# Regrouping the Vector engine's top-4 expert accumulation in the shared-expert phase: two token tiles advance together, spread over the first four steps of the shared loop

A Trainium2 kernel in raw Bass, reviewed for correctness before it was run.

## The reference

~~~python
import numpy as np
import jax
import jax.numpy as jnp
def _softmax(x, axis=-1):
    return jax.nn.softmax(x, axis=axis)
def _gelu(x):
    return jax.nn.gelu(x, approximate=True)
def _silu(x):
    return jax.nn.silu(x)
def _sigmoid(x):
    return jax.nn.sigmoid(x)
def _layernorm(x, axis=-1, eps=1e-05):
    m = jnp.mean(x, axis=axis, keepdims=True)
    v = jnp.var(x, axis=axis, keepdims=True)
    return (x - m) / jnp.sqrt(v + eps)
def _scatter_add(tgt, idx, src, axis=0):
    return tgt.at[idx].add(src)
def _segment_sum(src, seg, n):
    return jax.ops.segment_sum(src, seg, n)
kernel_name = 'mk_prb_d1_jaxref_r8_7db5b9'
def setup_inputs(seed: int=0):
    np.random.seed(seed)
    _w = jnp.asarray
    def _L0_attn_setup():
        import jax, jax.numpy as jnp
        import numpy as np
        HIDDEN = 256
        HEADS = 16
        HEAD_DIM = HIDDEN // HEADS
        KV_DIM = 128
        SLOPE = 0.0625
        def alibi_bias(seq_len):
            i = jnp.arange(seq_len)[:, None]
            j = jnp.arange(seq_len)[None, :]
            return jnp.where(j <= i, -SLOPE * (i - j).astype(jnp.float32), -jnp.inf)
        key = jax.random.key(seed)
        ks = jax.random.split(key, 6)
        B, S = (2, 256)
        s = 0.02
        return {'hidden_states': jax.random.normal(ks[0], (B, S, HIDDEN), jnp.float32), 'w_dkv': jax.random.normal(ks[1], (KV_DIM, HIDDEN), jnp.float32) * s, 'w_q': jax.random.normal(ks[2], (HIDDEN, HIDDEN), jnp.float32) * s, 'w_uk': jax.random.normal(ks[3], (HIDDEN, KV_DIM), jnp.float32) * s, 'w_uv': jax.random.normal(ks[4], (HIDDEN, KV_DIM), jnp.float32) * s, 'w_o': jax.random.normal(ks[5], (HIDDEN, HIDDEN), jnp.float32) * s}
    _L0_attn_in = _L0_attn_setup()
    def _L0_ffn_setup():
        import jax, jax.numpy as jnp
        import numpy as np
        B, S, H = (4, 128, 256)
        E, K, I, SI = (16, 4, 176, 704)
        def _silu_mul(gu, inter):
            return jax.nn.silu(gu[:, :inter]) * gu[:, inter:]
        key = jax.random.key(seed)
        ks = jax.random.split(key, 7)
        s = 0.02
        return {'hidden_states': jax.random.normal(ks[0], (B, S, H), jnp.float32), 'gate_w': jax.random.normal(ks[1], (E, H), jnp.float32) * s, 'expert_gate_up': jax.random.normal(ks[2], (E, 2 * I, H), jnp.float32) * s, 'expert_down': jax.random.normal(ks[3], (E, H, I), jnp.float32) * s, 'shared_gate_up': jax.random.normal(ks[4], (2 * SI, H), jnp.float32) * s, 'shared_down': jax.random.normal(ks[5], (H, SI), jnp.float32) * s, 'shared_gate_vec': jax.random.normal(ks[6], (1, H), jnp.float32) * s}
    _L0_ffn_in = _L0_ffn_setup()
    _d = {'L0_attn_hidden_states': _L0_attn_in['hidden_states'], 'L0_attn_w_dkv': _L0_attn_in['w_dkv'], 'L0_attn_w_q': _L0_attn_in['w_q'], 'L0_attn_w_uk': _L0_attn_in['w_uk'], 'L0_attn_w_uv': _L0_attn_in['w_uv'], 'L0_attn_w_o': _L0_attn_in['w_o'], 'L0_ffn_gate_w': _L0_ffn_in['gate_w'], 'L0_ffn_expert_gate_up': _L0_ffn_in['expert_gate_up'], 'L0_ffn_expert_down': _L0_ffn_in['expert_down'], 'L0_ffn_shared_gate_up': _L0_ffn_in['shared_gate_up'], 'L0_ffn_shared_down': _L0_ffn_in['shared_down'], 'L0_ffn_shared_gate_vec': _L0_ffn_in['shared_gate_vec']}
    _x0 = _d['L0_attn_hidden_states']
    _d['L0_attn_hidden_states'] = jax.random.normal(jax.random.fold_in(jax.random.key(seed), 1), (16, 256, 256), dtype=_x0.dtype)
    del _x0
    return _d
def reference(L0_attn_hidden_states, L0_attn_w_dkv, L0_attn_w_q, L0_attn_w_uk, L0_attn_w_uv, L0_attn_w_o, L0_ffn_gate_w, L0_ffn_expert_gate_up, L0_ffn_expert_down, L0_ffn_shared_gate_up, L0_ffn_shared_down, L0_ffn_shared_gate_vec):
    def _L0_attn_ref(hidden_states, w_dkv, w_q, w_uk, w_uv, w_o):
        import jax, jax.numpy as jnp
        import numpy as np
        HIDDEN = 256
        HEADS = 16
        HEAD_DIM = HIDDEN // HEADS
        KV_DIM = 128
        SLOPE = 0.0625
        def alibi_bias(seq_len):
            i = jnp.arange(seq_len)[:, None]
            j = jnp.arange(seq_len)[None, :]
            return jnp.where(j <= i, -SLOPE * (i - j).astype(jnp.float32), -jnp.inf)
        B, S, _ = hidden_states.shape
        scale = HEAD_DIM ** (-0.5)
        c_kv = hidden_states @ w_dkv.T
        q = (hidden_states @ w_q.T).reshape(B, S, HEADS, HEAD_DIM)
        k = (c_kv @ w_uk.T).reshape(B, S, HEADS, HEAD_DIM)
        v = (c_kv @ w_uv.T).reshape(B, S, HEADS, HEAD_DIM)
        scores = jnp.einsum('bqhd,bkhd->bhqk', q, k) * scale
        scores = scores + alibi_bias(S)[None, None]
        attn = jax.nn.softmax(scores, axis=-1)
        out = jnp.einsum('bhqk,bkhd->bqhd', attn, v).reshape(B, S, HIDDEN)
        return out @ w_o.T
    def _L0_ffn_ref(hidden_states, gate_w, expert_gate_up, expert_down, shared_gate_up, shared_down, shared_gate_vec):
        import jax, jax.numpy as jnp
        import numpy as np
        B, S, H = (4, 128, 256)
        E, K, I, SI = (16, 4, 176, 704)
        def _silu_mul(gu, inter):
            return jax.nn.silu(gu[:, :inter]) * gu[:, inter:]
        orig_shape = hidden_states.shape
        x = hidden_states.reshape(-1, H)
        router_logits = x @ gate_w.T
        routing_probs = jax.nn.softmax(router_logits.astype(jnp.float32), axis=-1)
        topk_w, topk_idx = jax.lax.top_k(routing_probs, K)
        topk_w = topk_w / topk_w.sum(axis=-1, keepdims=True)
        topk_w = topk_w.astype(x.dtype)
        combine = (jax.nn.one_hot(topk_idx, E, dtype=x.dtype) * topk_w[..., None]).sum(1)
        shared = _silu_mul(x @ shared_gate_up.T, SI) @ shared_down.T
        shared = shared * jax.nn.sigmoid(x @ shared_gate_vec.T)
        def step(acc, ew):
            w_gu, w_d, cw = ew
            h = _silu_mul(x @ w_gu.T, I)
            return (acc + h @ w_d.T * cw[:, None], None)
        acc0 = jnp.zeros_like(x)
        sparse, _ = jax.lax.scan(step, acc0, (expert_gate_up, expert_down, combine.T))
        return (shared + sparse).reshape(orig_shape)
    x = L0_attn_hidden_states
    xn = _layernorm(x, axis=-1)
    x = x + _L0_attn_ref(xn, L0_attn_w_dkv, L0_attn_w_q, L0_attn_w_uk, L0_attn_w_uv, L0_attn_w_o) + _L0_ffn_ref(xn, L0_ffn_gate_w, L0_ffn_expert_gate_up, L0_ffn_expert_down, L0_ffn_shared_gate_up, L0_ffn_shared_down, L0_ffn_shared_gate_vec)
    return x
_drawn_inputs = setup_inputs
def setup_inputs(seed=0):
    import zlib
    import numpy as np
    out = dict(_drawn_inputs(seed))
    spreads = {}
    factors = {'L0_attn_w_dkv': 8.0,
     'L0_attn_w_q': 8.0,
     'L0_attn_w_uk': 8.0,
     'L0_attn_w_uv': 8.0,
     'L0_attn_w_o': 8.0,
     'L0_ffn_gate_w': 8.0,
     'L0_ffn_expert_gate_up': 7.942,
     'L0_ffn_expert_down': 7.922,
     'L0_ffn_shared_gate_up': 3.994,
     'L0_ffn_shared_down': 3.982,
     'L0_ffn_shared_gate_vec': 8.0}
    for name, (base, spread) in spreads.items():
        noise = np.random.default_rng([zlib.crc32(name.encode()), seed]).standard_normal(out[name].shape)
        drawn = base * np.exp(spread * noise) if base else spread * noise
        out[name] = jnp.asarray(drawn.astype(out[name].dtype))
    for name, factor in factors.items():
        out[name] = (out[name] * factor).astype(out[name].dtype)
    return out
~~~

## The kernel before

This version passed the check below.

Parts that the change does not touch are left out, as marked.

~~~python
from contextlib import ExitStack
import numpy as np
import concourse.bass as bass
from concourse import mybir
F32 = mybir.dt.float32
F16 = mybir.dt.float16
BF16 = mybir.dt.bfloat16
U32 = mybir.dt.uint32
I32 = mybir.dt.int32
ALU = mybir.AluOpType
ACT = mybir.ActivationFunctionType
AX_X = mybir.AxisListType.X
P = 128
B, S, H = 16, 256, 256
TOK = B * S
HEADS, HD, KV = 16, 16, 128
E, TOPK, I, SI = 16, 4, 176, 704
KC = H // P
GT = 512
NG = TOK // GT
TT = GT // P
BG = GT // S
NF = -(-SI // P)
TILES = TOK // P
SLOT_TILES = (TOK * TOPK + E * (P - 1)) // P
PRE = 1
U = 4
SLOT_TILES = -(-SLOT_TILES // U) * U
NR = E + 1
EPS = 1e-5
NEWTON = 4
LN_STEPS = 4 + 3 * NEWTON
GU = 2 * I
EW = KC * GU + 2 * H
HALF = P // 2
assert P < I <= P + HALF and SI == (NF - 1) * P + HALF
FW = 2 * KC * P + H
W_F = E * EW
W_Q = W_F + NF * FW
W_DKV = W_Q + KC * H
W_UKV = W_DKV + KC * KV
W_O = W_UKV + 2 * H
W_R = W_O + KC * H
RPAD = 32
W_ALL = W_R + KC * RPAD
CH = 2 * FW
SMALL = [(W_ALL - CH, CH), (W_Q, W_ALL - CH - W_Q)]
SHARED = [(c, CH) for c in range(W_F, W_Q, CH)]
assert NF % 2 == 0 and EW <= CH and len(SMALL) == 2 and E == 2 * NG
XS, WS = 16.0, 256.0
XW = XS * WS
QS = 4.0
SC = QS * QS * HD ** 0.5
PS = 1024.0
SLOPE = 0.0625
NEG = -(2.0 ** 100)
UNITS = 12
QT = S // P
BANK_S, BANK_T, BANK_O, BANK_X = (0, 1, 2), (3, 4), 5, (6, 7)
LAG_T, LAG_LO, LAG_V = 2, 3, 4
def unit(u):
    if u < 4:
        return 0, [2 * (4 * (u // 2) + j) + u % 2 for j in range(4)], 1
    u -= 4
    return 1, [2 * (2 * (u // 2) + j) + u % 2 for j in range(2)], 2
def lagged(n, s, lag):
    if isinstance(n, int) and (n * UNITS + s - lag < 0 or n * UNITS + s - lag >= B * UNITS):
        return None
    return (s - lag) % UNITS
def build(nc, x, wall, ident, mask, auxq, auxk, iota, tri, tids, jrow, out):
    x_v = x.rearrange("(g t p) h -> g p t h", p=P, t=TT)
    xb_v = x.rearrange("(n t p) h -> n p t h", p=P, t=QT)
    out_v = out.rearrange("(g t p) h -> g p t h", p=P, t=TT)
    xn_d = nc.dram_tensor("xn_d", (TOK, H), F32, kind="Internal").ap()
    xn_v = xn_d.rearrange("(g t p) h -> g p t h", p=P, t=TT)
    base_d = nc.dram_tensor("base_d", (B, P, QT * H), F32, kind="Internal").ap()
    ids_d = nc.dram_tensor("ids_d", (P * SLOT_TILES, 1), I32, kind="Internal").ap()
    y_d = nc.dram_tensor("y_d", (SLOT_TILES * P, H), F32, kind="Internal").ap()
    with ExitStack() as ctx:
        def sb(name, shape, dt=F32):
            return ctx.enter_context(nc.sbuf_tensor(name, shape, dt))
        def sem(name):
            return ctx.enter_context(nc.semaphore(name))
        bank = [ctx.enter_context(nc.psum_tensor(f"bank{i}", [P, 512], F32)) for i in range(8)]
        bank16 = [b[:, :].bitcast(F16) for b in bank]
        whi = sb("whi", [P, W_ALL], F16)
        wlo = sb("wlo", [P, W_ALL], F16)
        xhi = sb("xhi", [P, KC, TOK], F16)
        xlo = sb("xlo", [P, KC, TOK], F16)
        idf = sb("idf", [P, P])
        idh = sb("idh", [P, P], F16)
        idb = sb("idb", [P, P], BF16)
        maskb = sb("maskb", [P, P], BF16)
        trih = sb("trih", [P, P], F16)
# ... lines 95 to 97 left out
        tid = sb("tid", [P, TILES], I32)
        cw4 = sb("cw4", [P, TILES, TOPK])
        sgate = sb("sgate", [P, TILES])
        slot = sb("slot", [P, TILES * TOPK], I32)
# ... lines 102 to 106 left out
        def view(at, shape, dt=F32):
            n = int(np.prod(shape))
            n32 = n if dt in (F32, I32, U32) else n // 2
            v = arena[:, at:at + n32]
            if dt != F32:
                v = v.bitcast(dt)
            names = "abcd"[:len(shape)]
            if len(shape) > 1:
                v = v.rearrange(f"p ({' '.join(names)}) -> p {' '.join(names)}", **dict(zip(names[1:], shape[1:])))
            return v, at + n32
        xin, a = view(0, [TT, H])
        xn, a = view(a, [TT, H])
        stage0, a = view(a, [CH])
        stage1, a = view(a, [CH])
        stage = [stage0, stage1]
        stats, a = view(a, [TT, 6])
# ... lines 123 to 180 left out
        baser, a = view(0, [TT, H])
        yout, a = view(a, [TT, H])
        yg, a = view(a, [TT, TOPK, H])
        idy, a = view(a, [TT, TOPK], I32)
        sgs, a = view(a, [2, GT])
        hf, a = view(a, [2, GT])
        hhi, a = view(a, [2, GT], F16)
        hlo, a = view(a, [2, GT], F16)
        acc, a = view(a, [TT, 2, H])
        const_in = sem("const_in")
        w_in = [sem(f"w_in{i}") for i in range(2)]
# ... lines 192 to 278 left out
        def cols(off, n, m):
            return whi[:, off + n * m:off + (n + 1) * m], wlo[:, off + n * m:off + (n + 1) * m]
        def link(eng, sem_, base_, ins, n):
            ins.then_inc(sem_, 1)
            eng.wait_ge(sem_, base_ + n)
        def attention(eng, step, extra, drain):
# ... lines 285 to 317 left out
        def _(sp):
# ... lines 319 to 323 left out
            for dst, src in ((idf[:, :], ident), (maskf[:, :], mask), (iot[:, :], iota), (trif[:, :], tri),
                             (aux[:, 0], auxq), (aux[:, 1], auxk), (tid[:, :], tids), (jr[0:1, :], jrow)):
                sp.dma_start(dst, src).then_inc(const_in, 16)
            for n, (c, m) in enumerate(SMALL):
                sp.dma_start(stage[n][:, 0:m], wall[:, c:c + m]).then_inc(w_in[n], 16)
            sp.wait_ge(small_done, 2)
            def expert_weights(g):
                for u in range(2):
                    sp.wait_ge(wlo_done, 2 * g + u + 1)
                    sp.dma_start(stage[u][:, 0:EW], wall[:, bass.ds((2 * g + u) * EW, EW)]).then_inc(w_in[u], 16)
            with sp.Fori(0, NG - 1) as g:
                expert_weights(g)
# ... lines 336 to 338 left out
            expert_weights(NG - 1)
            sp.wait_ge(xn_done, NG * TT)
            sp.dma_start(xn_v[NG - 1], xn).then_inc(xs_done, 16)
            for n, (c, m) in enumerate(SHARED):
                sp.wait_ge(wlo_done, n + 1 + E)
                sp.dma_start(stage[n % 2][:, 0:m], wall[:, c:c + m]).then_inc(w_in[n % 2], 16)
            sp.wait_ge(zero_done, 1)
            sp.dma_start(ids_d.rearrange("(p j) a -> p (j a)", p=P), ids[:, :]).then_inc(zero_done, 16)
            sp.wait_ge(xs_done, 16 * NG + 16)
            sp.wait_ge(place_done, 2)
            sp.dma_start(xres, xb_v[0]).then_inc(xres_in, 16)
# ... lines 350 to 363 left out
            with sp.Fori(0, NG - 1) as g:
                sp.wait_ge(d_used, g * TT + 8)
                sp.dma_start(baser_v, base_v[g + 1]).then_inc(base_in, 16)
                sp.wait_ge(tok_done, g * TT + 8)
                sp.dma_start(out_v[g], yout).then_inc(out_done, 16)
            sp.wait_ge(tok_done, NG * TT + 4)
            sp.dma_start(out_v[NG - 1], yout).then_inc(out_done, 16)
            sp.wait_ge(out_done, 16 * NG + 16)
        @block.gpsimd
        def _(pool):
# ... lines 374 to 384 left out
            for n, (c, m) in enumerate(SHARED):
                weights_lo(n + 3 + E, n % 2, slice(c, c + m), m)
            pool.wait_ge(wlo_done, 2 + E + len(SHARED))
            nc.gpsimd.tensor_copy(whi[HALF:, W_Q - H:W_Q], wlo[HALF:, W_Q - H:W_Q]).then_inc(pair_done, 1)
            pool.wait_ge(pair_done, E + 1)
            pool.wait_ge(place_done, 2)
            pool.wait_ge(zero_done, 17)
            def scatter(i):
                for u in range(2):
# ... lines 394 to 396 left out
                    nc.gpsimd.tensor_copy(idp[:, u, 0:TOPK], place[:, bass.ds(t * TOPK, TOPK)])
                    nc.gpsimd.tensor_copy(idp[:, u, TOPK:TOPK + 1], tid[:, bass.ds(t, 1)]).then_inc(copy_done[u], 1)
                    pool.wait_ge(zero_done, 17)
                    pool.wait_ge(copy_done[u], i)
# ... lines 401 to 407 left out
            while width > 1:
                width //= 2
                pool.wait_ge(te_step, E.bit_length() - width.bit_length())
                nc.gpsimd.tensor_tensor(ge[0:1, :, 0:width], ge[0:1, :, 0:width], ge[0:1, :, width:2 * width],
                                        ALU.add).then_inc(te_step, 1)
            pool.wait_ge(te_step, E.bit_length())
            nc.gpsimd.tensor_scalar(texp[:, :], ge[0:1, :, 0], float(EW), float(-EW), ALU.mult, ALU.add).then_inc(te_step, 1)
            pool.wait_ge(te_step, E.bit_length() + 1)
            for i in range(2):
                pool.wait_ge(scat[i], 64 * TILES // 2)
            nc.gpsimd.dma_start(ids[:, :], ids_d.rearrange("(p j) a -> p (j a)", p=P)).then_inc(ids_in, 16)
            pool.wait_ge(ids_in, 16)
            pool.wait_ge(xs_done, 16 * NG + 16)
            with pool.Fori(0, SLOT_TILES // U) as i:
                for u in range(U):
                    pool.wait_ge(tx_ps, i * U + u + 1)
                    nc.gpsimd.tensor_copy(idc[:, u:u + 1], ids[:, bass.ds(i * U + u, 1)]).then_inc(idc_done, 1)
                    pool.wait_ge(zero_done, 17)
                    pool.wait_ge(idc_done, i * U + u + 1)
                    nc.gpsimd.indirect_dma_start(xg[:, u], None, xn_d,
                                                 bass.IndirectOffsetOnAxis(idc[:, u:u + 1], 0)).then_inc(xg_in[u], 16)
            for u in range(U):
                pool.wait_ge(ys_done[u], 16 * SLOT_TILES // U + 16)
            with pool.Fori(0, NG) as g:
                for t in range(TT):
                    pool.wait_ge(tok_done, g * TT + t + 1)
                    nc.gpsimd.tensor_copy(idy[:, t], slot[:, bass.ds((g * TT + t) * TOPK, TOPK)]).then_inc(idy_done, 1)
                    pool.wait_ge(zero_done, 17)
                    pool.wait_ge(idy_done, g * TT + t + 1)
                    for k in range(TOPK):
                        nc.gpsimd.indirect_dma_start(yg[:, t, k], None, y_d,
                                                     bass.IndirectOffsetOnAxis(idy[:, t, k:k + 1], 0)).then_inc(yg_in[t], 16)
        @block.scalar
        def _(act):
# ... lines 442 to 455 left out
            for n, (c, m) in enumerate(SHARED):
                if n == 1:
                    act.wait_ge(top_done, NG)
                    nc.scalar.activation(e4, d4, ACT.Exp, scale=1.0 / XW)
                    nc.scalar.activation(tz, zs[:, :, 0], ACT.Tanh, scale=0.5 / XW).then_inc(e4_done, 1)
# ... lines 461 to 528 left out
            with act.Fori(0, NG) as g:
                for f in range(NF):
                    act.wait_ge(g_ps, g * NF + f + 1)
                    rows = slice(0, P if f < NF - 1 else HALF)
                    nc.scalar.activation(sgs[rows, f % 2], bank[2 * (f % 2)][rows, :], ACT.Silu, scale=1.0 / XW)\
                      .then_inc(silu_done, 1)
                    act.wait_ge(f_done, g * NF + f + 3)
                    if f == NF - 1:
                        nc.scalar.activation(hhi[HALF:, f % 2], hf[rows, f % 2], ACT.Copy)
                    nc.scalar.activation(hhi[rows, f % 2], hf[rows, f % 2], ACT.Copy).then_inc(fhi_done, 1)
        @block.vector
        def _(dve):
            V = nc.vector
            def norm(g):
# ... lines 543 to 552 left out
                n = 1
                def step(ins):
                    nonlocal n
                    n += 1
# ... lines 557 to 566 left out
                for t in range(TT):
                    V.tensor_scalar(xn[:, t], xin[:, t], mv[:, t, 0:1], rstd[:, t:t + 1],
                                    ALU.subtract, ALU.mult).then_inc(xn_done, 1)
            STEPS = 4
            def top(g):
                dve.wait_ge(rt_ps, g + 1)
                n = 0
                def step(ins):
                    nonlocal n
                    n += 1
# ... lines 577 to 600 left out
            def rows_turned_lo(g):
                for c in range(KC):
                    dve.wait_ge(xhi_done, g * KC + c + 1)
                    V.scalar_tensor_tensor(xlo[:, c, bass.ds(g * GT, GT)], bank[c][:, :], XS, xhi[:, c, bass.ds(g * GT, GT)],
                                           ALU.mult, ALU.subtract).then_inc(xlo_done, 1)
            norm(0)
            dve.wait_ge(const_in, 16 * 8)
# ... lines 608 to 615 left out
            V.memset(hx[:, :, I:2 * P], 0.0)
            for n, (c, m) in enumerate(SMALL):
                dve.wait_ge(whi_done, n + 1)
                V.scalar_tensor_tensor(wlo[:, c:c + m], stage[n][:, 0:m], WS, whi[:, c:c + m], ALU.mult, ALU.subtract)\
                 .then_inc(small_done, 1)
            with dve.Fori(0, NG - 1) as g:
                rows_turned_lo(g)
                norm(g + 1)
                top(g)
            rows_turned_lo(NG - 1)
            top(NG - 1)
            done = 0
            def step(ins):
                nonlocal done
                done += 1
                link(dve, pl_step, 0, ins, done)
            dve.wait_ge(top_done, NG)
            mskf = msk.rearrange("p t e -> p (t e)")
            src = 0
            with nc.allow_low_precision("counts up to 32"):
                step(V.tensor_copy(pre[:, 0, E:], mskf))
                for d in (1, 2, 4, 8, 16):
                    n = d * E
                    V.tensor_copy(pre[:, 1 - src, 0:n + E], pre[:, src, 0:n + E])
                    ins = V.tensor_tensor(pre[:, 1 - src, n + E:], pre[:, src, n + E:], pre[:, src, E:-n], ALU.add)
                    src = 1 - src
                    if d < TILES // 2:
                        step(ins)
                ins.then_inc(pre_done, 1)
            assert src == PRE
            dve.wait_ge(e4_done, 1)
            step(V.tensor_reduce(s4, e4, AX_X, ALU.add))
            step(V.reciprocal(r4, s4))
            V.tensor_tensor(cw4[:, :, :], e4, r4.rearrange("p (t a) -> p t a", a=1).broadcast_to([P, TILES, TOPK]), ALU.mult)
            V.tensor_scalar(sgate[:, :], tz, 1.0, 0.5 / XW, ALU.add, ALU.mult)
            dve.wait_ge(pos_ps, 1)
            step(V.tensor_scalar(nti, bank[1][:, 0:E], float(P - 1), None, ALU.add))
            step(V.tensor_scalar(nth, nti, P.bit_length() - 1, None, ALU.logical_shift_right))
            a_, b_ = scan0, scan1
            step(V.tensor_copy(a_[:, E:2 * E], nth))
            for d in (1, 2, 4, 8):
                step(V.tensor_tensor(b_[:, E:2 * E], a_[:, E:2 * E], a_[:, E - d:2 * E - d], ALU.add))
                a_, b_ = b_, a_
            first = a_[:, E - 1:2 * E - 1]
            V.tensor_copy(firsts[0:1], first[0:1])
            step(V.scalar_tensor_tensor(slf, first.rearrange("p (a e) -> p a e", a=1).broadcast_to([P, TILES, E]), float(P),
                                        bank[0][:, :].rearrange("p (t e) -> p t e", e=E), ALU.mult, ALU.add))
            step(V.tensor_tensor(prod.rearrange("p t (e k) -> p t e k", k=TOPK).rearrange("p t e k -> p (t e) k"),
                                 eq.rearrange("p t e k -> p (t e) k"),
                                 slf.rearrange("p t (e a) -> p (t e) a", a=1).broadcast_to([P, TILES * E, TOPK]), ALU.mult))
            step(V.tensor_reduce(slk.rearrange("p (t k) -> p t k", k=TOPK),
                                 prod.rearrange("p t (e k) -> p t k e", k=TOPK), AX_X, ALU.add))
            step(V.tensor_copy(slot[:, :], slk))
            step(V.tensor_scalar(ti, slot[:, :], P - 1, None, ALU.bitwise_and))
            step(V.tensor_copy(pf, ti))
            step(V.tensor_scalar(ti, slot[:, :], P.bit_length() - 1, None, ALU.logical_shift_right))
            step(V.tensor_copy(slk, ti))
            V.scalar_tensor_tensor(place[:, :], pf, float(SLOT_TILES), slk, ALU.mult, ALU.add).then_inc(place_done, 1)
            dve.wait_ge(place_done, 1)
            dve.wait_ge(xs_done, 16 * NG + 16)
            dve.wait_ge(wlo_done, 2 + E + len(SHARED))
            V.memset(vs[:, :, :, HD:HD + 1], 1.0)
            V.memset(qs[:, :, :, 48:64], 0.0)
# ... lines 679 to 684 left out
            def tile_out(n, qt, half):
                dve.wait_ge(pv_ps, n * UNITS + (12 if qt else 4))
                o = bank[BANK_O][:, :].rearrange("p (h c) -> p h c", h=HEADS)
                V.reciprocal(rrec[:, qt].rearrange("p (h a) -> p h a", a=1), o[:, :, HD:HD + 1]).then_inc(rrec_done, 1)
                dve.wait_ge(rrec_done, n * QT + qt + 1)
                V.tensor_tensor(onat[:, half, qt].rearrange("p (h d) -> p h d", d=HD), o[:, :, 0:HD],
                                rrec[:, qt].rearrange("p (h a) -> p h a", a=1).broadcast_to([P, HEADS, HD]),
                                ALU.mult).then_inc(o_used, 1)
            def row_max(n, u):
                qt, heads, nk = unit(u)
                dve.wait_ge(s_ps, n * UNITS + u + 1)
                V.tensor_reduce(nmax[:, u % 3, 0:len(heads)],
                                bank[BANK_S[u % 3]][:, :].rearrange("p (h k) -> p h k", k=nk * P),
                                AX_X, ALU.max, negate=True).then_inc(max_done, 1)
            def bias(n, u):
                heads = unit(u)[1]
                dve.wait_ge(max_done, n * UNITS + u + 1)
                V.tensor_scalar(nbias[:, u % 3, 0:len(heads)], nmax[:, u % 3, 0:len(heads)], 1.0 / SC, None,
                                ALU.mult).then_inc(bias_done, 1)
            def extra(n, s, half):
                m = n + 1
                here = not isinstance(n, int) or n < B - 1
                before = not isinstance(n, int) or n > 0
                to = 1 - half
                if s == 0 and here:
                    dve.wait_ge(chi_done, m + 1)
                    V.scalar_tensor_tensor(clo, bank[BANK_X[1]][:, 0:S], XS / XW, chi, ALU.mult, ALU.subtract)\
                     .then_inc(clo_done, 1)
                if s == 1 and here:
                    dve.wait_ge(qhi_done, m + 1)
                    qv = qs.rearrange("p t h d -> p (t h) d")
                    V.scalar_tensor_tensor(qv[:, :, HD:2 * HD], bank[BANK_X[0]][:, :].rearrange("p (h d) -> p h d", d=HD),
                                           QS / XW, qv[:, :, 0:HD], ALU.mult, ALU.subtract).then_inc(qlo_done, 1)
                if s in (3, 4) and here:
                    t = s - 3
                    x_ = bank[BANK_X[1 - t]]
                    dve.wait_ge(kvhi_done, m * QT + t + 1)
                    V.scalar_tensor_tensor(ks[:, t, :, 2 * HD:3 * HD], x_[:, 0:H].rearrange("p (h d) -> p h d", d=HD),
                                           QS / XW, ks[:, t, :, 0:HD], ALU.mult, ALU.subtract)
                    v = vs[:, to * QT + t]
                    V.scalar_tensor_tensor(v[:, :, HD + 2:2 * HD + 2], x_[:, H:2 * H].rearrange("p (h d) -> p h d", d=HD),
                                           XS / XW, v[:, :, 0:HD], ALU.mult, ALU.subtract).then_inc(kvlo_done, 1)
                if s in (6, 10) and here:
                    t = (s - 6) // 4
                    dve.wait_ge(kT_ps, m * QT + t + 1)
                    V.tensor_copy(kT[:, :, to * S + t * P:to * S + (t + 1) * P],
                                  bank16[BANK_X[0]].rearrange("p (c q) -> p c q", c=8)).then_inc(kT_done, 1)
                if s == 5 and before:
                    dve.wait_ge(ohi_done, n)
                    V.scalar_tensor_tensor(olo.rearrange("p c q -> p (c q)"), bank[BANK_X[1]][:, :], 1.0,
                                           ohi.rearrange("p c q -> p (c q)"), ALU.mult, ALU.subtract).then_inc(olo_done, 1)
                if s == 8 and before:
                    dve.wait_ge(xres_in, n * 16)
                    dve.wait_ge(bs_done, n * 16)
                    dve.wait_ge(wo_ps, n)
                    V.scalar_tensor_tensor(base.rearrange("p t h -> p (t h)"), bank[BANK_X[0]][:, :], 1.0 / XW,
                                           xres.rearrange("p t h -> p (t h)"), ALU.mult, ALU.add).then_inc(base_done, 1)
            def step(n, s, half, extra):
                if lagged(n, s, 0) is not None:
# ... lines 744 to 748 left out
                if lagged(n, s, LAG_LO) is not None:
                    dve.wait_ge(pthi_done, n * UNITS + s - LAG_LO + 1)
                    V.scalar_tensor_tensor(ptlo[:, (s - LAG_LO) % 4], bank[BANK_T[(s - LAG_LO) % 2]][:, :], PS,
                                           pthi[:, (s - LAG_LO) % 4], ALU.mult, ALU.subtract).then_inc(ptlo_done, 1)
                v = lagged(n, s, LAG_V)
                if v == 3:
                    tile_out(n, 0, half)
                if v == 11:
                    tile_out(n - 1, 1, 1 - half)
                if s and s not in (7, 11):
                    extra(n, s - 1, half)
            V.tensor_tensor(ge[0:1], jr[0:1, :].rearrange("p (j a) -> p j a", a=1).broadcast_to([1, SLOT_TILES, E]),
                            firsts[0:1].rearrange("p (a e) -> p a e", a=1).broadcast_to([1, SLOT_TILES, E]),
                            ALU.is_ge).then_inc(te_step, 1)
            attention(dve, step, extra, LAG_V)
            def rows_lo(n, u):
                dve.wait_ge(xgh_done, n + 1)
                V.scalar_tensor_tensor(xgl[:, u % 2], bank[u % 2][:, 0:2 * P], XS, xgh[:, u % 2], ALU.mult,
                                       ALU.subtract).then_inc(xgl_done, 1)
            def inner(n, u):
                dve.wait_ge(sg_done, n + 1)
                V.scalar_tensor_tensor(hx[:, u % 2, 0:I], bank[2 + u % 2][:, I:2 * I], XS / XW, sg[:, u % 2],
                                       ALU.mult, ALU.mult)
                V.scalar_tensor_tensor(hx[:, u % 2, P + HALF:I + HALF], bank[2 + u % 2][:, I + P:2 * I], XS / XW,
                                       sg[:, u % 2, P:I], ALU.mult, ALU.mult).then_inc(h_done, 1)
            def inner_lo(n, u):
                dve.wait_ge(hth_done, n + 1)
                V.scalar_tensor_tensor(htl[:, u % 2], bank[4 + u % 2][:, 0:2 * P], 1.0, hth[:, u % 2], ALU.mult,
                                       ALU.subtract).then_inc(htl_done, 1)
            def rows_out(n, u, rounds):
                if u % 2 == 0:
                    return
                dve.wait_ge(y_ps, n + 1)
                dve.wait_ge(ys_done[u], rounds * 16 + 16)
                V.tensor_scalar(yb[:, u], bank[7][:, 0:H], 1.0 / XW, None, ALU.mult).then_inc(y_done[1], 1)
            expert_rounds(dve, (rows_lo, inner, inner_lo, rows_out))
            def shared_inner(g, f):
                dve.wait_ge(silu_done, g * NF + f + 1)
                if f < NF - 1:
                    dve.wait_ge(u_ps, g * (NF - 1) + f + 1)
                    rows, up = slice(0, P), bank[2 * (f % 2) + 1][:, :]
                else:
                    rows, up = slice(0, HALF), bank[2 * (f % 2)][HALF:, :]
                V.scalar_tensor_tensor(hf[rows, f % 2], up, XS / XW, sgs[rows, f % 2],
                                       ALU.mult, ALU.mult).then_inc(f_done, 1)
                dve.wait_ge(fhi_done, g * NF + f + 1)
                V.tensor_tensor(hlo[rows, f % 2], hf[rows, f % 2], hhi[rows, f % 2], ALU.subtract).then_inc(flo_done, 1)
            def shared_out(g):
                dve.wait_ge(base_in, g * 16 + 16)
                dve.wait_ge(d_ps, g * NF + NF)
                for t in range(TT):
                    V.scalar_tensor_tensor(acc[:, t, 0], bank[4 + t // 2][:, (t % 2) * H:(t % 2 + 1) * H],
                                           sgate[:, bass.ds(g * TT + t, 1)], baser[:, t], ALU.mult,
                                           ALU.add).then_inc(d_used, 1)
            def expert_sum(g, t):
                tk = g * TT + t
                if t == 0:
                    dve.wait_ge(out_done, g * 16 + 16)
                dve.wait_ge(yg_in[t], g * 64 + 64)
                dve.wait_ge(d_used, tk + 5)
                for k in range(TOPK):
                    if k:
                        dve.wait_ge(acc_done, (TOPK - 1) * tk + k)
                    dst = yout[:, t] if k == TOPK - 1 else acc[:, t, (k + 1) % 2]
                    ins = V.scalar_tensor_tensor(dst, yg[:, t, k], cw4[:, bass.ds(tk, 1), k].rearrange("p a -> p a"),
                                                 acc[:, t, k % 2], ALU.mult, ALU.add)
                    ins.then_inc(tok_done if k == TOPK - 1 else acc_done, 1)
            for f in range(NF):
                shared_inner(0, f)
            with dve.Fori(1, NG) as g:
                shared_out(g - 1)
                for f in range(NF):
                    shared_inner(g, f)
                    if f < TT:
                        expert_sum(g - 1, f)
            shared_out(NG - 1)
            for t in range(TT):
                expert_sum(NG - 1, t)
        @block.tensor
        def _(pe):
            mm = nc.tensor.matmul
            def three(dst, pairs, start=True, stop=True, **more):
                n = 0
                for (lh, ll), (rh, rl) in pairs:
                    for a, b in ((lh, rh), (lh, rl), (ll, rh)):
                        last = mm(dst, a, b, start=start and n == 0, stop=stop and n == 3 * len(pairs) - 1, **more)
                        n += 1
                return last
            pe.wait_ge(prep, 1)
            pe.wait_ge(small_done, 2)
            with pe.Fori(0, NG) as g:
                pe.wait_ge(xn_done, g * TT + TT)
                for c in range(KC):
                    for t in range(TT):
                        last = nc.tensor.transpose(bank[c][:, t * P:(t + 1) * P], xn[:, t, c * P:(c + 1) * P], idf[:, :])
                    last.then_inc(xt_ps, 1)
                pe.wait_ge(xhi_done, g * KC + KC)
                pe.wait_ge(xlo_done, g * KC + KC)
                for t in range(TT):
                    ts = bass.ds(g * GT + t * P, P)
                    last = three(bank[2][:, t * RPAD:t * RPAD + NR],
                                 [((xhi[:, k, ts], xlo[:, k, ts]), [w[:, 0:NR] for w in cols(W_R, k, RPAD)]) for k in range(KC)])
                last.then_inc(rt_ps, 1)
            pe.wait_ge(pre_done, 1)
            mm(bank[0][:, :], onesh[:, :], pre[:, PRE, 0:TILES * E], start=True, stop=False)
            mm(bank[0][:, :], trih[:, :], msk.rearrange("p t e -> p (t e)"), start=False, stop=True)
            mm(bank[1][:, 0:E], onesh[:, :], pre[:, PRE, TILES * E:], start=True, stop=True).then_inc(pos_ps, 1)
            pe.wait_ge(aux_done, 1)
            def scores(n, u, half):
                qt, heads, nk = unit(u)
                dst = bank[BANK_S[u % 3]][:, :].rearrange("p (h k) -> p h k", k=nk * P)
                if u == 0:
                    pe.wait_ge(qT_done, n * QT + QT)
                    pe.wait_ge(kT_done, n * QT + QT)
                if not isinstance(n, int) or n * UNITS + u >= 3:
                    pe.wait_ge(exp_done, n * UNITS + u - 2)
                b0 = half * S
                for j, h in enumerate(heads):
                    r = 64 * (h % 2)
                    last = mm(dst[:, j], qT[r:r + 64, h // 2, b0 + qt * P:b0 + (qt + 1) * P],
                              kT[r:r + 64, h // 2, b0:b0 + nk * P],
                              start=j == 0, stop=False, skip_group_check=True)
                last = mm(dst[:, :, (nk - 1) * P:nk * P], idb[:, :],
                          maskb[:, :].rearrange("p (a k) -> p a k", a=1).broadcast_to([P, len(heads), P]),
                          start=False, stop=True, skip_group_check=True)
                last.then_inc(s_ps, 1)
# ... lines 875 to 897 left out
            def extra(n, s, half):
                m = n + 1
                here = not isinstance(n, int) or n < B - 1
                before = not isinstance(n, int) or n > 0
                if s == 0 and here:
                    ts = bass.ds(m * S, S)
                    three(bank[BANK_X[1]][:, 0:S],
                          [(cols(W_DKV, k, KV), (xhi[:, k, ts], xlo[:, k, ts])) for k in range(KC)]).then_inc(c_ps, 1)
                if s == 1 and here:
                    for t in range(QT):
                        ts = bass.ds(m * S + t * P, P)
                        last = three(bank[BANK_X[0]][:, t * H:(t + 1) * H],
                                     [((xhi[:, k, ts], xlo[:, k, ts]), cols(W_Q, k, H)) for k in range(KC)])
                    last.then_inc(q_ps, 1)
                if s in (3, 4) and here:
                    t = s - 3
                    pe.wait_ge(clo_done, m + 1)
# ... lines 915 to 917 left out
                    three(bank[BANK_X[1 - t]][:, :], [((chi[:, ts], clo[:, ts]), cols(W_UKV, 0, 2 * H))]).then_inc(kv_ps, 1)
                if s in (7, 9) and here:
                    t = (s - 7) // 2
                    if t:
# ... lines 922 to 927 left out
                    last.then_inc(qT_ps, 1)
                if s in (6, 10) and here:
                    t = (s - 6) // 4
                    if not t:
                        pe.wait_ge(kvlo_done, m * QT + 2)
                    elif before:
                        pe.wait_ge(base_done, n)
                    else:
                        pe.wait_ge(kT_done, m * QT + 1)
                    for c in range(8):
                        last = nc.tensor.transpose(bank16[BANK_X[0]][:, c * P:(c + 1) * P],
                                                   ks[:, t, 2 * c:2 * c + 2].rearrange("p h d -> p (h d)"), idh[:, :])
                    last.then_inc(kT_ps, 1)
                if s == 5 and before:
                    pe.wait_ge(o_used, n * QT + 1)
                    if here:
# ... lines 944 to 948 left out
                    last.then_inc(oT_ps, 1)
                if s == 8 and before:
                    pe.wait_ge(olo_done, n)
                    if here:
# ... lines 953 to 958 left out
            def step(n, s, half, extra):
# ... lines 960 to 964 left out
                if v is not None:
                    values(n, s, v, half if s >= LAG_V else 1 - half)
                extra(n, s, half)
            attention(pe, step, extra, LAG_V)
            pe.wait_ge(wlo_done, 2 + E + len(SHARED))
            pe.wait_ge(base_done, B)
            pe.wait_ge(pair_done, E + 1)
            pe.wait_ge(te_step, E.bit_length() + 1)
            offs = [pe.alloc_register(f"expert_columns{u}") for u in range(U)]
            def expert(n, u):
                pe.reg_load(offs[u], texp[0:1, bass.ds(n, 1)])
            def columns_of(u):
                return pe.snap(offs[u], min_val=0, max_val=(E - 1) * EW)
            def rows(n, u, rounds):
                pe.wait_ge(xg_in[u], rounds * 16 + 16)
# ... lines 980 to 983 left out
            def gate_up(n, u):
# ... lines 985 to 987 left out
                three(bank[2 + u % 2][:, 0:GU],
                      [((xgh[:, u % 2, c * P:(c + 1) * P], xgl[:, u % 2, c * P:(c + 1) * P]),
                        [w[:, bass.ds(off + c * GU, GU)] for w in (whi, wlo)]) for c in range(KC)]).then_inc(gu_ps, 1)
            def turn(n, u):
                pe.wait_ge(h_done, n + 3)
# ... lines 993 to 996 left out
            def down(n, u, rounds):
# ... lines 998 to 1001 left out
                three(y, [((hth[:, u % 2, 0:P], htl[:, u % 2, 0:P]),
                           [w[:, bass.ds(off + KC * GU, H)] for w in (whi, wlo)])], stop=False)
                c = off + KC * GU + H
                mm(y, hth[:, u % 2, P:2 * P], whi[:, bass.ds(c, H)], start=False, stop=False)
                mm(y, htl[0:I - P, u % 2, P:2 * P], whi[0:I - P, bass.ds(c, H)], start=False, stop=True).then_inc(y_ps, 1)
            last_round = SLOT_TILES // U
            def take(i, u):
                for k, stepk in enumerate((rows, gate_up, turn, down)):
                    n = i * U + u - k
                    if k == 2 and not (isinstance(i, int) and i * U + u >= SLOT_TILES):
                        expert(i * U + u, u)
                    if isinstance(i, int) and not 0 <= n < SLOT_TILES:
                        continue
                    r = i if u >= k else i - 1
                    if k in (0, 3):
                        stepk(n, (u - k) % U, r)
                    else:
                        stepk(n, (u - k) % U)
            for u in range(U):
# ... lines 1021 to 1026 left out
            with pe.Fori(0, NG) as g:
                gs = bass.ds(g * GT, GT)
                for f in range(NF + 1):
# ... lines 1030 to 1038 left out
                    if f:
                        pe.wait_ge(flo_done, g * NF + f)
                        if f == 1:
                            pe.wait_ge(d_used, g * TT + 4)
                        o = W_F + (f - 1) * FW + 2 * KC * P
                        for t in range(TT):
# ... lines 1045 to 1080 left out
def constants():
# ... lines 1082 to 1089 left out
    iota = np.tile(np.arange(E, dtype=f32), (P, 1))
# ... lines 1091 to 1094 left out
def kernel(**inputs):
# ... lines 1096 to 1107 left out
    args = [nc.dram_tensor(f"in_{n}", v.shape, mybir.dt.from_np(v.dtype), kind="ExternalInput").ap()
            for n, v in arrays.items()]
    out = nc.dram_tensor("out", (TOK, H), F32, kind="ExternalOutput").ap()
# ... lines 1111 to 1114 left out
~~~

## The change

The change shortens the stalls in the final weighted sum of each token's four expert rows. Each tile formerly ran its four dependent multiply-adds back to back, waiting for the previous one every time. Now two tiles of a pair alternate, so each wait on `acc_done` has another tile's instruction in front of it. The work is split so that every one of the first four shared-expert steps still issues four accumulation instructions: two values of `k` for two tiles.

~~~diff
--- before.py
+++ after.py
@@ -45,9 +45,9 @@
 W_ALL = W_R + KC * RPAD
 CH = 2 * FW
 SMALL = [(W_ALL - CH, CH), (W_Q, W_ALL - CH - W_Q)]
 SHARED = [(c, CH) for c in range(W_F, W_Q, CH)]
-assert NF % 2 == 0 and EW <= CH and len(SMALL) == 2 and E == 2 * NG
+assert NF % 2 == 0 and TT == TOPK == 4 and EW <= CH and len(SMALL) == 2 and E == 2 * NG
 XS, WS = 16.0, 256.0
 XW = XS * WS
 QS = 4.0
 SC = QS * QS * HD ** 0.5
@@ -799,32 +799,35 @@
                 for t in range(TT):
                     V.scalar_tensor_tensor(acc[:, t, 0], bank[4 + t // 2][:, (t % 2) * H:(t % 2 + 1) * H],
                                            sgate[:, bass.ds(g * TT + t, 1)], baser[:, t], ALU.mult,
                                            ALU.add).then_inc(d_used, 1)
-            def expert_sum(g, t):
-                tk = g * TT + t
-                if t == 0:
+            def expert_sums(g, f):
+                pair, k0 = f // 2, 2 * (f % 2)
+                if f == 0:
                     dve.wait_ge(out_done, g * 16 + 16)
-                dve.wait_ge(yg_in[t], g * 64 + 64)
-                dve.wait_ge(d_used, tk + 5)
-                for k in range(TOPK):
-                    if k:
-                        dve.wait_ge(acc_done, (TOPK - 1) * tk + k)
-                    dst = yout[:, t] if k == TOPK - 1 else acc[:, t, (k + 1) % 2]
-                    ins = V.scalar_tensor_tensor(dst, yg[:, t, k], cw4[:, bass.ds(tk, 1), k].rearrange("p a -> p a"),
-                                                 acc[:, t, k % 2], ALU.mult, ALU.add)
-                    ins.then_inc(tok_done if k == TOPK - 1 else acc_done, 1)
+                for k in (k0, k0 + 1):
+                    for j in range(2):
+                        t = 2 * pair + j
+                        if k == 0:
+                            dve.wait_ge(yg_in[t], g * 64 + 64)
+                            dve.wait_ge(d_used, g * TT + t + 5)
+                        else:
+                            dve.wait_ge(acc_done, (g * 2 + pair) * 2 * (TOPK - 1) + (k - 1) * 2 + j + 1)
+                        dst = yout[:, t] if k == TOPK - 1 else acc[:, t, (k + 1) % 2]
+                        ins = V.scalar_tensor_tensor(dst, yg[:, t, k], cw4[:, bass.ds(g * TT + t, 1), k].rearrange("p a -> p a"),
+                                                     acc[:, t, k % 2], ALU.mult, ALU.add)
+                        ins.then_inc(tok_done if k == TOPK - 1 else acc_done, 1)
             for f in range(NF):
                 shared_inner(0, f)
             with dve.Fori(1, NG) as g:
                 shared_out(g - 1)
                 for f in range(NF):
                     shared_inner(g, f)
                     if f < TT:
-                        expert_sum(g - 1, f)
+                        expert_sums(g - 1, f)
             shared_out(NG - 1)
-            for t in range(TT):
-                expert_sum(NG - 1, t)
+            for f in range(TT):
+                expert_sums(NG - 1, f)
         @block.tensor
         def _(pe):
             mm = nc.tensor.matmul
             def three(dst, pairs, start=True, stop=True, **more):
~~~

## The check

The check is the build for the chip, then a run in the instruction-level simulator with its race detector on. The run must end, and the outputs must be finite and agree with the reference within bounds. The ways it can end:

A. it passes
B. a data race: two accesses to the same memory (SBUF, PSUM or DRAM) that nothing orders, a PSUM bank conflict among them
C. a semaphore race: a wait that different increments can meet, or an increment or clear that is not ordered with a wait and can change what the wait sees
D. deadlock or hang: instructions wait on each other for ever, whether the build finds the cycle, the simulator stops, or the run times out
E. NaN or inf turns up in an output or on the way
F. wrong values: finite, but they differ from the reference by more than the check allows
G. a read of memory that was never written or still holds another tile's data, or an access out of bounds
H. the build refuses the kernel: no space, an operand or instruction that the hardware rules do not allow, or a check of the builder such as low-precision accumulation
I. the chip stops the program with an error

## The review, before the run

**Coverage.** `pair, k0 = f // 2, 2 * (f % 2)` gives f=0: tiles 0,1 with k=0,1; f=1: the same tiles with k=2,3; f=2 and f=3: tiles 2,3 likewise. All 16 (t, k) products of a group are issued once. `NF` is 6, so `if f < TT` reaches f=0..3. The epilogue uses `range(TT)`. The new assert holds: `TT` = 512/128 = 4 and `TOPK` = 4.

**`acc_done` counts.** This is the place that deserves the least trust, because the target formula is new. Every k below 3 increments it, so a pair gives 6 and a group 12, as before.
- The pair's base is `(g * 2 + pair) * 2 * (TOPK - 1)` = 12g + 6·pair.
- The increments then arrive as k0j0=1, k0j1=2, k1j0=3, k1j1=4, k2j0=5, k2j1=6.
- The wait adds `(k - 1) * 2 + j + 1`. For k=1 it is 1, 2; for k=2 it is 3, 4; for k=3 it is 5, 6. Each names exactly the same tile's previous product.
- Checked across trips: g=1, pair 0, k=1, j=0 waits for 13. Group 0 ends at 12, and 13 is the first product of group 1.

Only Vector instructions in queue order increment it. Waiting for an intermediate value of back-to-back increments is already the pattern of `d_used`.

**`acc` slots.** k=0 reads slot 0 and writes slot 1; k=1 reads 1 and writes 0; k=2 reads 0 and writes 1; k=3 reads 1 and writes `yout`. Each overwrite follows a wait for the instruction that last read that slot. The next `shared_out` overwrites slot 0, whose last reader was k=2, already waited for by k=3. Slot 1 is next written by the following group's k=0, after `out_done` of the previous group, which depends on all its `tok_done` increments. The two tiles of a pair touch disjoint columns.

**`d_used`.** It starts at 4, so tile t of `shared_out(g)` brings it to 4g+t+5. The wait `g * TT + t + 5` is exact and precedes the first read of slot 0.

**`yg` and `yg_in`.** `g * 64 + 64` covers all four gathers of 16, and is taken at k=0 before any read of that tile. The later f step needs no new wait. The Pool refills `yg[:, t]` only after `tok_done` reaches `g * TT + t + 1`.

**`tok_done`.** The k=3 instructions run in tile order 0,1 and then 2,3, so the n-th increment still belongs to tile n. Swapped tiles would have let the Pool overwrite rows still being read, but the order is kept. The last read of `yg[:, t]` is the instruction that carries the increment.

**`yout`.** The first write comes at f=1, after the `out_done` wait at f=0. For g=7 the target is 128: the initial 16 plus seven stores.

**Deadlock.** Tile 1's gather is now waited for at f=0 and tile 3's at f=2. Group g's gathers need only group g-1's `tok_done`, finished in the earlier trip. SP's store needs that group's `tok_done`, which completes at f=3 of the same trip. TensorE's wait on `d_used` does not depend on the expert sums of the same trip. No cycle appears.

**PSUM and the shared path.** The moved code touches no bank. `shared_inner` and `shared_out` keep their places and waits, so `hf`, `hlo` and banks 0 to 5 keep their order.

**Build and numerics.** The wait expressions take the same values 12g+1 to 12g+12 as before. Nested products of `g - 1` were already used in `(TOPK - 1) * tk`. The `cw4` slice and operand shapes are unchanged, with tk written out. Each tile still sums k=0..3 in the same order, so its rounding is identical.

Chances: A 95%, B 1.5%, C 1%, D 0.8%, E 0.1%, F 0.7%, G 0.3%, H 0.5%, I 0.1%.

Forecast: A

## The result

The version passed the check.

## Which parts matter

Each of these was run through the same check:

- the change without its part at lines 49 to 49 (from `assert NF % 2 == 0 and EW <= CH and len(SMALL) == 2 and E == 2 * NG`) of the kernel before: passed the check

## Why

**The counter `acc_done`.** Two waits per pair at each of k=1, 2 and 3, one for each tile, now go through `(g * 2 + pair) * 2 * (TOPK - 1) + (k - 1) * 2 + j + 1`. Vector issues k in the outer loop and j in the inner one, and every product except k=3 increments the counter. A pair therefore adds six in the order k0j0, k0j1, k1j0, k1j1, k2j0, k2j1. The base for group g and pair p is 12g + 6p, and tile j's wait at k names position 2(k-1)+j+1, which is that tile's own previous product.

In trip g=3 of the dynamic loop the call is `expert_sums(2, f)`. At f=2 its k=1, j=0 wait is (2·2+1)·6+0+0+1 = 31. Before that pair 24 + 6 = 30 increments have been made, so 31 is the pair's first product.

Small slips here would break it; none was run.
- Leaving out `pair` would make the second pair's targets six too low. The waits would already be met, and a product could read an `acc` slot still being written.
- A target that no earlier increment reaches would stop Vector, since only its own later instructions could raise the counter.
- Keeping the old formula would also misname the awaited product, because the tiles now interleave.

**The two `acc` slots.** A product reads `acc[:, t, k % 2]` and writes `acc[:, t, (k + 1) % 2]`, or `yout[:, t]` at k=3. From k=1 on, the wait for the tile's previous product covers the value to be read and, at k=1 and k=2, the slot to be overwritten. `shared_out` overwrites slot 0 only after k=3 has waited for k=2, the last reader. Slot 1 is next written at k=0 of the following group. That follows the `out_done` wait at f=0, and SP's store behind it needs all four `tok_done` increments of the previous group.

**The order of `tok_done`.** Pool refills `yg[:, t]` after `pool.wait_ge(tok_done, g * TT + t + 1)`, so the n-th increment must belong to tile n. The k=3 products run as tiles 0, 1 at f=1 and 2, 3 at f=3. A pairing such as tiles 0 and 2 would have released a buffer whose tile was still to be read. That variant was not run.

**Gathers and first reads.** At k=0 each tile waits for `g * 64 + 64` on `yg_in[t]`, four gathers of 16, and for `d_used` at `g * TT + t + 5`. Later products of the tile come after k=0 in the same queue. Tiles 1 and 3 are now awaited one step earlier, but in Pool's loop their gathers wait on Vector only through the previous group's `tok_done`, so no cycle forms.

**The values.** Each tile still sums k = 0, 1, 2, 3 in that order from the same start, so the rounding is unchanged.

**The assert.** The version without the changed line 49 also passed. The assert emits no instruction, and with `TT` = `TOPK` = 4 it holds already. It guards other sizes, where pairs of tiles and pairs of k would no longer fill the four steps.

**Not settled.** The starting values of `tok_done`, `d_used` and `out_done` are set on lines not printed. They follow only from the waits that are printed, such as `sp.wait_ge(tok_done, NG * TT + 4)`. No timing is shown, so whether the stalls shrank is open.

## On a chip

The Trainium skill's page on VectorE reports that a same-engine read after write can see stale data without a semaphore, and the code orders the chain with `acc_done` increments attached to the products themselves and waits on them. The same page reports that one intervening Vector instruction also removed the stale read in its measurements, so with the tiles alternating a missing wait might not show there. No chip run is shown, and any gain in speed from alternating the tiles is unmeasured.

## The review in hindsight

The forecast was right. The deciding step was listing the increments as "k0j0=1, k0j1=2, k1j0=3" and so on, then checking that every wait lands on the same tile's previous product, including across the group boundary at 13.

The second useful step was asking which consumer depends on the order of `tok_done`, and finding that Pool's refill of `yg[:, t]` needs tile order. The `acc` slots were also followed into the next group through `out_done`.

One statement is firmer than the printed text allows: that `d_used` "starts at 4" and `out_done` has an "initial 16". Both are inferences from the printed waits, though the inference is sound because the version before used the same offsets and passed.

## What to carry to other kernels

When dependent chains are interleaved under one shared counter, write out the new sequence of increments and check each wait against the exact product it must name, across one group boundary as well. Then find every consumer that reads meaning into the order of another counter, such as a refill that takes the n-th increment for tile n. Keep a wait between dependent Vector instructions even in one queue: the Trainium skill's page on VectorE says the pipeline drain does not make a read after write safe.
